# A change to a kernel

A Trainium2 kernel in raw Bass. Each change is traced through the code before it is run; then its result is given, and at the end why.

## The inputs

From the reference program:

~~~python
kernel_name = 'mk_recurrent_d4_jaxref_r8_c3e849'
~~~

The reference program's inputs, by name, type and shape:

~~~text
L0_attn_hidden_states: float32 [16, 256, 128]
L0_attn_alpha: float32 [1, 1, 128]
L0_attn_fc_w: float32 [128, 128]
L0_attn_fc_b: float32 [128]
L0_attn_fc_r_w: float32 [128, 128]
L0_attn_fc_r_b: float32 [128]
L0_attn_fc_i_w: float32 [128, 128]
L0_attn_fc_i_b: float32 [128]
L0_attn_fc_gate_w: float32 [128, 128]
L0_attn_fc_gate_b: float32 [128]
L0_attn_norm_w: float32 [128]
L0_attn_norm2_w: float32 [128]
L0_attn_mlp_gate_w: float32 [384, 128]
L0_attn_mlp_gate_b: float32 [384]
L0_attn_mlp_fc_w: float32 [384, 128]
L0_attn_mlp_fc_b: float32 [384]
L0_attn_out_w: float32 [128, 384]
L0_attn_out_b: float32 [128]
L0_ffn_wqkv: float32 [2, 128, 1536]
L0_ffn_q_scale: float32 [2, 64]
L0_ffn_k_scale: float32 [2, 64]
L0_ffn_wo: float32 [2, 512, 128]
L0_ffn_ln_g: float32 [2, 128]
L0_ffn_ln_b: float32 [2, 128]
L0_ffn_w1: float32 [2, 128, 682]
L0_ffn_b1: float32 [2, 682]
L0_ffn_w2: float32 [2, 341, 128]
L0_ffn_b2: float32 [2, 128]
L1_attn_w_attn: float32 [384, 128]
L1_attn_w_proj: float32 [128, 128]
L1_ffn_Wg: float32 [128, 8]
L1_ffn_bg: float32 [8]
L1_ffn_W1: float32 [8, 128, 512]
L1_ffn_b1: float32 [8, 512]
L1_ffn_W2: float32 [8, 512, 128]
L1_ffn_b2: float32 [8, 128]
L2_attn_Wqa: float32 [128, 64]
L2_attn_Wqb: float32 [64, 128]
L2_attn_Wkva: float32 [128, 32]
L2_attn_Wkvb: float32 [32, 64]
L2_attn_Wout: float32 [128, 128]
L2_attn_bout: float32 [128]
L2_ffn_W1: float32 [512, 128]
L2_ffn_b1: float32 [512]
L2_ffn_W2: float32 [128, 512]
L2_ffn_b2: float32 [128]
L3_attn_W_kv: float32 [128, 32]
L3_attn_g_kv: float32 [32]
L3_attn_W_kdec: float32 [32, 128]
L3_attn_W_vdec: float32 [32, 128]
L3_attn_W_q: float32 [128, 64]
L3_attn_W_qdec: float32 [64, 128]
L3_attn_W_krope: float32 [128, 512]
L3_attn_W_qrope: float32 [64, 512]
L3_attn_W_o: float32 [128, 128]
L3_ffn_w_freq_real: float32 [128, 128]
L3_ffn_w_freq_imag: float32 [128, 128]
L3_ffn_bias: float32 [128]
~~~

## The kernel

This version passes the check below. Parts that the changes do not touch are left out, as marked.

~~~python
from contextlib import ExitStack
import numpy as np
import concourse.bass as bass
from concourse import mybir
ALU = mybir.AluOpType
ACT = mybir.ActivationFunctionType
AX = mybir.AxisListType
F32 = mybir.dt.float32
BF16 = mybir.dt.bfloat16
I32, U32 = mybir.dt.int32, mybir.dt.uint32
P = 128
B, L = 16, 256
N = B * L
TILE = 512
NT = N // TILE
U = 4
H16, D8 = 16, 8
HP = H16 // 2
KEY_LAG, VALUE_ROW, RING = 4, 2, 4
# ... lines 20 to 23 left out
NEXP, EH = 8, 512
# ... lines 25 to 52 left out
    fr = (t[:, None] * inv[None, :]).astype(np.float32).astype(np.float64).T
    base = (half.astype(np.float64) + 0.4 * D64) / (1.4 * D64)
# ... lines 55 to 57 left out
        both = -0.5 * np.concatenate([sign * a, a], 0).T
# ... lines 59 to 63 left out
    fr = np.outer(np.arange(L, dtype=np.float32), inv).astype(np.float32).astype(np.float64)
# ... lines 65 to 69 left out
    fr = np.outer(np.arange(L, dtype=np.float32), inv).astype(np.float32).astype(np.float64)
# ... lines 71 to 89 left out
    rows = np.stack([hi, mid, lo]).reshape(3, -1)
# ... lines 91 to 93 left out
    at, where = 0, {}
# ... lines 95 to 125 left out
        at, width = where[name]
# ... lines 127 to 142 left out
def layer_norm(k, call, src, dst, shift=False, affine=None, gate=None, jobs=()):
    nc, s = k.nc, k.s
    base = call * NT
    cols = lambda t: slice(t * TILE, (t + 1) * TILE)
    places, bank, col = [], 6, 0
# ... lines 148 to 159 left out
        block = ctx.enter_context(nc.Block())
        if shift or gate is not None:
            @block.gpsimd
            def _(pool):
                if shift:
                    rows = hs[64:128, :, :].rearrange("p u (b l) -> p (u b) l", l=L)
                    nc.gpsimd.memset(rows[:, :, 0:1], 0.0).then_inc(s.ln_zero, 1)
                    pool.wait_ge(s.ln_zero, k.shifts + 1)
                for t in range(NT):
                    if shift:
                        pool.wait_ge(s.ln_free, base + t + 1)
                        nc.gpsimd.tensor_copy(hs[0:64, t % U, :], src[0:64, cols(t)]).then_inc(s.ln_copied, 1)
                    else:
                        pool.wait_ge(s.gate_times, gate * NT + t + 1)
                        nc.gpsimd.tensor_tensor(src[:, cols(t)], src[:, cols(t)], k.Y[:, cols(t)], ALU.add
                                                ).then_inc(s.gate_added, 1)
# ... lines 176 to 198 left out
        def _(act):
            if gate is not None:
                for t in range(NT):
                    nc.scalar.activation(k.Y[:, cols(t)], k.Y[:, cols(t)], ACT.Silu).then_inc(s.silu, 1)
            def square(t):
                act.wait_ge(s.ln_centred, base + t + 1)
                nc.scalar.activation(sq[:, t % U, :], k.ps[:, t % U, :], ACT.Square).then_inc(s.ln_squared, 1)
            def rsqrt(t):
                act.wait_ge(s.ln_var, base + t + 1)
                nc.scalar.activation(rs[:, t % U, :], k.ps[:, U + t % U, :], ACT.Abs_reciprocal_sqrt, bias=k.eps5[:, 0:1]
                                     ).then_inc(s.ln_rstd, 1)
            def square_root(t):
                act.wait_ge(s.ln_rstd, base + t + 1)
                nc.scalar.activation(y2[:, t % U, :], rs[:, t % U, :], ACT.Square).then_inc(s.ln_rstd2, 1)
            norm_steps(act, (0, square), (2, rsqrt), (2, square_root))
# ... lines 214 to 250 left out
def rms_norm(k, call, src, dst, weight, rows=P, mean="mean", before=None):
    nc, s = k.nc, k.s
    base = call * NT
    cols = lambda t: slice(t * TILE, (t + 1) * TILE)
# ... lines 255 to 259 left out
        block = ctx.enter_context(nc.Block())
        x = lambda t: k.ps[0:rows, t % U, :] if before else src[:, cols(t)]
        @block.tensor
        def _(pe):
            def product(t):
                if before:
                    pe.wait_ge(s.rms_free, base + t + 1)
                    nc.tensor.matmul(k.ps[0:rows, t % U, :], before[0], before[1][:, cols(t)], start=True, stop=True
                                     ).then_inc(s.rms_product, 1)
            def square_mean(t):
                pe.wait_ge(s.rms_squared, base + t + 1)
                nc.tensor.matmul(k.ps[0:rows, U + t % U, :], k.cf(mean, rows=rows, n=rows), sq[0:rows, t % U, :],
                                 start=True, stop=True).then_inc(s.rms_mean, 1)
            norm_steps(pe, (0, product), (1, square_mean))
        @block.scalar
        def _(act):
            def square(t):
                act.wait_ge(s.rms_free, base + t + 1)
                if before:
                    act.wait_ge(s.rms_product, t + 1)
                nc.scalar.activation(sq[0:rows, t % U, :], x(t), ACT.Square).then_inc(s.rms_squared, 1)
            def rsqrt(t):
                act.wait_ge(s.rms_mean, base + t + 1)
                nc.scalar.activation(rs[0:rows, t % U, :], k.ps[0:rows, U + t % U, :], ACT.Abs_reciprocal_sqrt,
                                     bias=k.eps6[0:rows, 0:1]).then_inc(s.rms_rstd, 1)
            def square_root(t):
                act.wait_ge(s.rms_rstd, base + t + 1)
                nc.scalar.activation(y2[0:rows, t % U, :], rs[0:rows, t % U, :], ACT.Square).then_inc(s.rms_rstd2, 1)
            norm_steps(act, (0, square), (2, rsqrt), (2, square_root))
# ... lines 289 to 304 left out
def double_norm(k, call, rms_call, src, mid, dst, weight, rows=P, mean="mean", before=None, gate=None, jobs=(), load=None, ready=None):
    nc, s, ps = k.nc, k.s, k.ps
    base, rbase = call * NT, rms_call * NT
    cols = lambda t: slice(t * TILE, (t + 1) * TILE)
    places, bank, col = [], 6, 0
# ... lines 310 to 322 left out
        sb = lambda n, shape: ctx.enter_context(nc.sbuf_tensor(f"dn_{n}{call}", shape, F32))
# ... lines 324 to 326 left out
        block = ctx.enter_context(nc.Block())
        if load is not None:
            @block.sync
            def _(sp):
                sp.dma_start(load[0][:], load[1]).then_inc(s.load_late, 16)
        if gate is not None:
            @block.gpsimd
            def _(pool):
                for t in range(NT):
                    pool.wait_ge(s.gate_times, gate * NT + t + 1)
                    nc.gpsimd.tensor_tensor(src[:, cols(t)], src[:, cols(t)], k.Y[:, cols(t)], ALU.add).then_inc(s.gate_added, 1)
# ... lines 338 to 440 left out
def feed_forward(k, call, units, src, chunks, gate_w, gate_b, value_w, value_b, out_w, out_b, resid, dst):
    nc, s = k.nc, k.s
    nch = len(chunks)
    base = call * NT
    RH = 3 if value_w else 4
    with ExitStack() as ctx:
        gl = ctx.enter_context(nc.sbuf_tensor(f"ff_gl{call}", [P, RH, TILE], F32))
        hid = ctx.enter_context(nc.sbuf_tensor(f"ff_hid{call}", [P, RH, TILE], F32))
        block = ctx.enter_context(nc.Block())
# ... lines 450 to 480 left out
        def _(act):
            with act.Fori(0, NT // U) as turn:
                i = turn * U
                for n, (u, c) in enumerate(seq):
                    lo, w = chunks[c]
                    unit = units + i * nch + n
                    act.wait_ge(s.ff_gate, unit + 1)
                    if value_w:
                        act.wait_ge(s.ff_value_used, unit + 1)
                        to = gl[0:w, n % RH, :]
                    else:
                        act.wait_ge(s.ff_hid_used, unit + 1)
                        to = hid[0:w, n % RH, :]
                    g = nc.scalar.activation(to, k.ps[0:w, n % RH, :], ACT.Gelu, bias=gate_b(c, w))
                    g.then_inc(s.ff_gelu, 1)
# ... lines 496 to 523 left out
    XN, S, Y = k.XN, k.S, k.Y
# ... lines 525 to 527 left out
    sp = outer.enter_context(nc.sbuf_tensor("mix_sp", [P, 6], F32))
    with ExitStack() as ctx:
        ig = ctx.enter_context(nc.sbuf_tensor("mix_i", [P, 2, TILE], F32))
        block = ctx.enter_context(nc.Block())
        @block.tensor
        def _(pe):
            with pe.Fori(0, NT // 2) as turn:
                i = turn * 2
                for u in range(2):
                    pe.wait_ge(s.mix_used, i + u + 1)
                    for n, name in enumerate(("fr", "fi", "fc")):
                        nc.tensor.matmul(k.ps[:, 2 * n + u, :], w(name), Hb[:, tok(i + u)], start=True, stop=True
                                         ).then_inc(s.mix_product, 1)
        @block.scalar
        def _(act):
            nc.scalar.activation(sp[:, 0:1], w("alpha"), ACT.Abs).then_inc(s.sp_step, 1)
            act.wait_ge(s.sp_step, 1)
            nc.scalar.activation(sp[:, 1:2], sp[:, 0:1], ACT.Exp, scale=-1.0).then_inc(s.sp_step, 1)
            act.wait_ge(s.sp_step, 2)
            nc.scalar.activation(sp[:, 2:3], sp[:, 1:2], ACT.Ln, bias=k.cf("ones", n=1)).then_inc(s.sp_step, 1)
            with act.Fori(0, NT // 2) as turn:
                i = turn * 2
                for u in range(2):
                    act.wait_ge(s.mix_product, 3 * (i + u) + 2)
                    nc.scalar.activation(R[:, tok(i + u)], k.ps[:, u, :], ACT.Sigmoid, bias=w("fr_b"))
                    nc.scalar.activation(ig[:, u, :], k.ps[:, 2 + u, :], ACT.Sigmoid, bias=w("fi_b")
                                         ).then_inc(s.mix_sigmoid, 1)
        @block.vector
        def _(dve):
            nc.vector.tensor_scalar(sp[:, 3:4], w("alpha"), 0.0, None, ALU.max).then_inc(s.sp_max, 1)
            dve.wait_ge(s.sp_max, 1)
            dve.wait_ge(s.sp_step, 3)
            nc.vector.tensor_tensor(sp[:, 5:6], sp[:, 3:4], sp[:, 2:3], ALU.add).then_inc(s.sp_max, 1)
            dve.wait_ge(s.sp_max, 2)
            nc.vector.tensor_scalar(sp[:, 4:5], sp[:, 5:6], -8.0, None, ALU.mult).then_inc(s.sp_coef, 1)
            with dve.Fori(0, NT // 2) as turn:
                i = turn * 2
                for u in range(2):
                    dve.wait_ge(s.mix_sigmoid, i + u + 1)
                    dve.wait_ge(s.mix_product, 3 * (i + u) + 3)
                    nc.vector.scalar_tensor_tensor(out=Uv[:, tok(i + u)], in0=k.ps[:, 4 + u, :], scalar=w("fc_b"),
                                                   in1=ig[:, u, :], op0=ALU.add, op1=ALU.mult).then_inc(s.mix_used, 1)
# ... lines 570 to 572 left out
        block = ctx.enter_context(nc.Block())
        @block.tensor
        def _(pe):
            for t in range(NT):
                nc.tensor.matmul(k.ps[:, t, :], w("gate"), Hb[:, t * TILE:(t + 1) * TILE], start=True, stop=True
                                 ).then_inc(s.gate_product, 1)
        @block.scalar
        def _(act):
            act.wait_ge(s.sp_coef, 1)
            for c in range(NC):
                cols = slice(c * 2 * TILE, (c + 1) * 2 * TILE)
                nc.scalar.activation(R[:, cols], R[:, cols], ACT.Exp, scale=sp[:, 4:5]).then_inc(s.decay, 1)
            for c in range(NC):
                act.wait_ge(s.decay2, c + 1)
                nc.scalar.activation(a2[:, c, :], a2[:, c, :], ACT.Sqrt, scale=-1.0, bias=k.cf("ones", n=1)
                                     ).then_inc(s.keep, 1)
            for t in range(NT):
                act.wait_ge(s.gate_product, t + 1)
                nc.scalar.activation(GT[:, t * TILE:(t + 1) * TILE], k.ps[:, t, :], ACT.Gelu, bias=w("gate_b")
                                     ).then_inc(s.gate_ready, 1)
        @block.gpsimd
        def _(pool):
            for c in range(NC):
                cols = slice(c * 2 * TILE, (c + 1) * 2 * TILE)
                pool.wait_ge(s.decay, c + 1)
                nc.gpsimd.tensor_tensor(a2[:, c, :], R[:, cols], R[:, cols], ALU.mult).then_inc(s.decay2, 1)
            for t in range(NT):
                cols = slice(t * TILE, (t + 1) * TILE)
                pool.wait_ge(s.gated, t + 1)
                nc.gpsimd.tensor_tensor(Uv[:, cols], Uv[:, cols], XN[:, cols], ALU.add).then_inc(s.hs2, 1)
# ... lines 603 to 623 left out
def every_row(step, tail, slots):
    for i in range(B + tail):
        step(i, i % slots)
def done(i, lag):
    return min(max(i - lag + 1, 0), B) if isinstance(i, int) else i - lag + 1
def live(i, lag):
    return not isinstance(i, int) or 0 <= i - lag < B
LA_GROUPS = 2
def local_attention(k, layer, w, rope, X0, Yd):
    nc, s, ps = k.nc, k.s, k.ps
    row0 = layer * B
    QSLOTS, VSLOTS, MSLOTS = 4, 3, 2
# ... lines 636 to 638 left out
    with ExitStack() as ctx:
        sb = lambda n, shape, dt=F32: ctx.enter_context(nc.sbuf_tensor(f"la{layer}_{n}", shape, dt))
# ... lines 641 to 643 left out
        V = sb("v", [P, VSLOTS, NB, 4, D64])
# ... lines 645 to 667 left out
        block = ctx.enter_context(nc.Block())
# ... lines 669 to 797 left out
                    m = nc.tensor.matmul(ps[:, 1, 0:L], w("wo", c * P, P), oT[:, c, :], start=(c == 0), stop=(c == 3))
# ... lines 799 to 1005 left out
def quad_attention(k, call, scale, stack_rows, rounds, product_at, value_from, value_w, out_w, out_b, make):
    nc, s, ps = k.nc, k.s, k.ps
    slots = 4
    row0 = call * B
    rd0, sd0, md0 = k.rounds, k.stack_dmas, k.max_dmas
    with ExitStack() as ctx:
        sb = lambda n, shape, dt=F32: ctx.enter_context(nc.sbuf_tensor(f"at{call}_{n}", shape, dt))
        a = Core()
        a.row0, a.rd0, a.slots = row0, rd0, slots
# ... lines 1015 to 1017 left out
        SCORE, KEYED, VALUE, BACK = 3, 4, 5, 6
        KEY_LAG, VALUE_LAG = 5, 7
# ... lines 1020 to 1033 left out
        V = sb("v", [P, slots, 2, 8, 64])
# ... lines 1035 to 1046 left out
        block = ctx.enter_context(nc.Block())
# ... lines 1048 to 1101 left out
        def _(pe):
# ... lines 1103 to 1185 left out
            def keyed(i, n, x):
                row, p = KEYED + (x < KEY_LAG), (x - KEY_LAG) % HP
# ... lines 1188 to 1216 left out
            def step(i, n):
                for x in range(HP):
# ... lines 1219 to 1222 left out
                    if x % 2 == 1:
                        row = KEYED + (x < VALUE_LAG)
# ... lines 1225 to 1242 left out
        def _(act):
            a.act_init(act)
            def step(i, n):
                b = row0 + i
                for x in range(HP):
# ... lines 1248 to 1251 left out
                    row = KEYED + (x < KEY_LAG)
# ... lines 1253 to 1264 left out
                    if live(i, VALUE_ROW) and x == 2:
# ... lines 1266 to 1271 left out
                        to = V[:, (n - VALUE_ROW) % slots, :, :, :].rearrange("p q i (s c) -> p (q i s) c", c=32)
                        nc.scalar.copy(to[:, :, 0:D8], ps[:, 0, L:2 * L].rearrange("p (g d) -> p g d", d=D8)
                                       ).then_inc(s.at_vread, 1)
                    if live(i, BACK) and x == 3:
                        act.wait_ge(s.at_out, b - BACK + 1)
                        to = k.S[:, bass.ds((i - BACK) * L, L)]
# ... lines 1278 to 1281 left out
                        m.then_inc(s.at_stored, 1)
# ... lines 1283 to 1287 left out
        def _(dve):
            nc.vector.memset(a.Ks[:], 1.0).then_inc(s.at_zeroed, 1)
            def step(i, n):
                b = row0 + i
                for x in range(HP):
# ... lines 1293 to 1314 left out
                    if live(i, VALUE) and x == 7:
# ... lines 1316 to 1321 left out
                        nc.vector.tensor_tensor(ot[:].rearrange("p q (g s d) -> p (q g) s d", s=2, d=D8),
                                                each[:, :, 0:16].rearrange("p g (s d) -> p g s d", d=D8),
# ... lines 1324 to 1330 stand in the diff
    rd0, sd0, md0 = k.rounds, k.stack_dmas, k.max_dmas
    with ExitStack() as ctx:
        sb = lambda n, shape, dt=F32: ctx.enter_context(nc.sbuf_tensor(f"at{call}_{n}", shape, dt))
        a = Core()
        a.row0, a.rd0, a.slots = row0, rd0, slots
        make(a, sb)
        nm = 2
        last = stack_rows + 1
        xv = sb("xv", [value_from[0], slots, L])
        a.Qs = sb("qs", [P, slots, HP * L], a.dtype)
        a.Ks = sb("ks", [P, slots, HP * L], a.dtype)
        V = sb("v", [P, slots, 4, HP, 32])
# ... lines 1343 to 1355 left out
        KEYED = (((0, 0), (3, 256)), ((1, 0), (2, 192)))
        block = ctx.enter_context(nc.Block())
        @block.sync
        def _(sp):
# ... lines 1360 to 1362 left out
            def step(i, n):
# ... lines 1364 to 1370 left out
                if live(i, 1):
# ... lines 1372 to 1376 left out
                    for dst, src in a.stack_loads(nr):
                        sp.dma_start(dst, src).then_inc(s.at_stacked, 16)
                if live(i, 0):
                    a.wait_parts(sp, i)
                    if live(i, slots):
# ... lines 1382 to 1388 stand in the diff
            nc.gpsimd.memset(V[:], 0.0).then_inc(s.at_init, 1)
            pool.wait_ge(s.at_init, 4 * call + 2)
# ... lines 1391 to 1394 left out
            def step(i, n):
# ... lines 1396 to 1398 left out
                if live(i, VALUE_ROW - 1):
                    if live(i, VALUE_ROW - 1 + slots):
# ... lines 1401 to 1406 stand in the diff
            def earlier(i, x):
                if 6 <= i < B:
                    return
                at_least(pe, s.at_turned, row0 + done(i - (x <= 0), 5))
                at_least(pe, s.at_mt, row0 + done(i - (x <= 1), 3))
                at_least(pe, s.at_stored, row0 + done(i - (x <= 2), 5))
                at_least(pe, s.at_vread, row0 + done(i - (x <= 4), VALUE_ROW))
            def product(i, n, r):
                at_least(pe, s.at_used, rd0 + rounds * i + max(r - 1, 0))
# ... lines 1416 to 1424 left out
            def value_rows(i, n):
                earlier(i, 4)
                pe.wait_ge(s.at_fetched, row0 + done(i, VALUE_ROW))
# ... lines 1428 to 1448 left out
            def output(i):
# ... lines 1450 to 1452 left out
                nc.tensor.matmul(ps[:, 0, 0:L], out_w, oT[:], start=True, stop=True).then_inc(s.at_out, 1)
            def stacks(n, h, e, rows):
                r, c = slice(64 * e, 64 * e + rows), slice(h * L, (h + 1) * L)
                return a.Qs[r, n, c], a.Ks[r, n, c]
            def masks(bank, name, first, apart):
                for c in range(2):
                    for e in range(2):
                        r = slice(64 * e, 64 * e + 64)
                        out = ps[64 * c:64 * c + 64, bank + e, first:first + 2 * apart].rearrange("p (b t) -> p b t", b=2)[:, :, 0:64]
                        rows = k.cb(name, 64 * e, 64)[r, :].unsqueeze(1).to_broadcast([64, 2, 64])
                        m = nc.tensor.matmul(out, k.cb("ident", 64 * e, 64)[r, :], rows, start=False, stop=True,
                                             skip_group_check=True)
# ... lines 1465 to 1470 stand in the diff
                for j, col in SCORED[x % 2]:
                    for c in range(2):
                        for e in range(2):
                            q, kk = stacks(n, x // 2 * 2 + c, e, stack_rows)
# ... lines 1475 to 1492 left out
            def values(i, n, half, blocks):
# ... lines 1494 to 1497 left out
                for j in blocks:
                    unit = 0 if j in (0, 3) else 1
                    col = dict(KEYED[unit])[j]
                    for e in range(2):
                        for g in range(2):
                            to = 32 * (2 * e + g)
# ... lines 1504 to 1508 left out
            def step(i, n):
                for x in range(HP):
                    if live(i, 2):
                        scores(i - 2, (n - 2) % slots, x)
                    row = 3 + (x < KEY_LAG)
# ... lines 1514 to 1521 left out
                    if live(i, 0) and x in product_at:
                        product(i, n, product_at[x])
                    if live(i, VALUE_ROW) and x == 4:
                        value_rows(i, (n - VALUE_ROW) % slots)
                    if live(i, 4) and x == 7:
# ... lines 1527 to 1532 stand in the diff
            a.act_init(act)
            def step(i, n):
                b = row0 + i
                for x in range(HP):
# ... lines 1537 to 1540 left out
                    row = 3 + (x < KEY_LAG)
                    if live(i, row):
# ... lines 1543 to 1558 left out
                    if live(i, VALUE_ROW) and x == 4:
# ... lines 1560 to 1565 left out
                        to = V[:, (n - VALUE_ROW) % slots, :, :, :].rearrange("p j g c -> p (j g) c")
                        for c in range(2):
                            half = slice(64 * c, 64 * c + 64)
# ... lines 1569 to 1574 stand in the diff
            nc.vector.memset(a.Ks[:], 1.0).then_inc(s.at_zeroed, 1)
            def step(i, n):
                b = row0 + i
                for x in range(HP):
                    if live(i, 2):
# ... lines 1580 to 1585 left out
                        for j, col in SCORED[x % 2]:
                            m = nc.vector.tensor_reduce(m2[:, r, j, x // 2:HP:4], ps[:, 2:4, col:col + 64 * (j + 1)], AX.X,
                                                        ALU.max, negate=True)
                        m.then_inc(s.at_max, 1)
                    if live(i, 0):
                        a.vector_round(dve, i, n, x)
# ... lines 1592 to 1601 stand in the diff
                        at_least(dve, s.at_back, b - 4)
                        each = ps[:, 0, :].rearrange("p (g c) -> p g c", c=32)
                        nc.vector.reciprocal(rec[:], each[:, :, 16:18]).then_inc(s.at_rec, 1)
                        dve.wait_ge(s.at_rec, b - 3)
                        wide = [P, 16, 2, D8]
# ... lines 1607 to 1612 stand in the diff
def split_stacks(k, a, sb, name):
    nc, s = k.nc, k.s
# ... lines 1615 to 1617 left out
    scr = nc.dram_tensor(f"scratch_{name}", (a.slots, 9, P, L), BF16)
    def scratch_stores(i):
        to = scr[i % a.slots].rearrange("c p t -> p c t")
        part = a.parts[:, i % 2]
        again = lambda m, times: part[:, m:m + 1, L:2 * L].to_broadcast([P, times, L])
        return [(to[:, 0:3], part[:, :, 0:L]), (to[:, 3:6], again(0, 3)), (to[:, 6:8], again(1, 2)),
# ... lines 1624 to 1634 left out
    def leading(act, i, src):
        at_least(act, s.at_scratch, 64 * (a.row0 + i - 1))
        nc.scalar.copy(a.parts[:, i % 2, 0, :], src).then_inc(s.at_hi, 1)
# ... lines 1638 to 1648 left out
def alibi_attention(k, w, alibi, moe):
    nc, s, ps = k.nc, k.s, k.ps
    def make(a, sb):
# ... lines 1652 to 1663 left out
        def load(sp):
            for j, c, r in parts:
                sp.dma_start(k.Y[r, 0:half], alibi[j][:, c * half:(c + 1) * half]).then_inc(s.alibi_loaded, 16)
# ... lines 1667 to 1675 left out
        def cast(act):
            act.wait_ge(s.alibi_loaded, 64)
            nc.scalar.copy(rows16[:], k.Y[:, 0:half]).then_inc(s.alibi_cast, 1)
# ... lines 1679 to 1683 left out
        def act_round(act, i, n, x):
            if x == 4:
                act.wait_ge(s.at_product, a.rd0 + i + 1)
# ... lines 1687 to 1690 left out
        def vector_round(dve, i, n, x):
            if x == 4:
                a.rest(dve, i, ps[:, 0, :]).then_inc(s.at_res, 1)
                dve.wait_ge(s.at_res, a.row0 + i + 1)
                nc.vector.sem_inc(s.at_used, 1)
        a.vector_round = vector_round
    quad_attention(k, 0, float(1 / np.sqrt(8.0)), 54, 1, {4: (0,)}, (P, k.XN), w("wv"), w("wo"), None, make)
def rope8_attention(k, w, fold):
    nc, s, ps = k.nc, k.s, k.ps
    def make(a, sb):
# ... lines 1701 to 1708 left out
        def vector_round(dve, i, n, x):
            if x in (4, 5):
                r = x - 4
                dve.wait_ge(s.at_product, a.rd0 + 2 * i + r + 1)
                at_least(dve, s.at_sum, 2 * i + r - 1)
                nc.vector.tensor_tensor(ta[:, r, :], ps[:, 0, 0:L], w("cos"), ALU.mult)
                nc.vector.tensor_tensor(tb[:, r, :], ps[:, 0, L:2 * L], w("sin"), ALU.mult).then_inc(s.at_used, 1)
# ... lines 1716 to 1718 left out
        def pool_round(pool, i, n, x):
            if live(i, 0) and x in (5, 6):
                r = x - 5
                pool.wait_ge(s.at_used, a.rd0 + 2 * i + r + 1)
# ... lines 1723 to 1727 left out
        def act_round(act, i, n, x):
            if x == 6:
                act.wait_ge(s.at_sum, 2 * i + 2)
                a.leading(act, i, tq[:].rearrange("p a t -> p (a t)"))
            if x == 7:
# ... lines 1733 to 1739 stand in the diff
        a.dtype = F32
        a.scratched = lambda rows: 64 * a.row0 + 32 * rows
        ta, tb = sb("ta", [P, 2, 2 * L]), sb("tb", [P, 2, 2 * L])
        qk = sb("parts", [P, 2, 5, L])
        scr = nc.dram_tensor("scratch_latent", (a.slots, 2, 5 * P, L), F32)
# ... lines 1745 to 1752 left out
        def wait_parts(sp, i):
            sp.wait_ge(s.at_content, i + 1)
            sp.wait_ge(s.at_sum, 2 * B + 4 * (i + 1))
        a.wait_parts = wait_parts
        def product(i, r):
# ... lines 1758 to 1763 left out
            src = fold[:, P:5 * P] if r < 3 else w("kr")
# ... lines 1765 to 1767 left out
        def act_round(act, i, n, x):
            if x == 2:
                act.wait_ge(s.at_product, a.rd0 + 5 * i + 1)
# ... lines 1771 to 1773 left out
        def vector_round(dve, i, n, x):
            if x == 3:
                dve.wait_ge(s.at_content, i + 1)
                nc.vector.sem_inc(s.at_used, 1)
            p = PRODUCTS.get(x, 0)
            if p > 0:
                c, e = (p - 1) % 2, p % 2
                dve.wait_ge(s.at_product, a.rd0 + 5 * i + p + 1)
# ... lines 1782 to 1786 left out
                nc.vector.tensor_tensor(tb[:, e, L:2 * L], two[:, 0, :], sin[:, L:2 * L], ALU.mult).then_inc(s.at_used, 1)
        a.vector_round = vector_round
        def pool_round(pool, i, n, x):
            p = PRODUCTS.get(x, 0)
            if live(i, 0) and p > 0:
                c, e = (p - 1) % 2, p % 2
                pool.wait_ge(s.at_used, a.rd0 + 5 * i + p + 1)
                if p == 1:
                    at_least(pool, s.at_scratch, a.scratched(i))
# ... lines 1796 to 1802 stand in the diff
    XT = NCH + NEXP - 1
    XN, tokens = k.XN, k.Y
# ... lines 1805 to 1811 left out
    at = sb("at", [P, NCH, NEXP])
# ... lines 1813 to 1821 left out
    tiles = sb("tiles", [P, NEXP])
# ... lines 1823 to 1835 left out
    def sp_step(sp, i, weights):
        if i == 1:
            sp.dma_start(k.w2b[:], weights[1]).then_inc(s.load_moe, 16)
        if i == B - 1:
            sp.wait_ge(s.moe_scattered, 16 * NCH)
            sp.dma_start(k.Y[:], weights[0]).then_inc(s.load_moe, 16)
# ... lines 1842 to 1878 left out
            nc.tensor.matmul(ps[:, 2, n:2 * n], k.cf("before"), flat, start=True, stop=True
                             ).then_inc(s.moe_prefix, 1)
# ... lines 1881 to 1889 left out
    def dve_step(dve, i):
        n = NCH * NEXP
        wide = [P, NCH, NEXP]
        if i == FIRST:
# ... lines 1894 to 1898 left out
            nc.vector.tensor_reduce(best[:], gs[:], AX.X, ALU.max).then_inc(s.moe_hot, 1)
# ... lines 1900 to 1942 left out
def experts(k, g):
    nc, s, ps = k.nc, k.s, k.ps
# ... lines 1945 to 1952 left out
    with ExitStack() as ctx:
        sb = lambda n, shape, dt=F32: ctx.enter_context(nc.sbuf_tensor(f"moe_{n}", shape, dt))
# ... lines 1955 to 1964 left out
        with nc.Block() as block:
            @block.sync
            def _(sp):
                sp.wait_ge(s.moe_scattered, 16 * g.NCH)
                for j in range(2):
                    sp.dma_start(xs[:, cuts[j]:cuts[j + 1], :], g.by_tile(g.sorted_in, cuts[j], cuts[j + 1])
                                 ).then_inc(s.moe_sorted, 16)
                    sp.wait_ge(s.moe_sorted, 16 * (j + 1))
                for lo, hi in ((0, XT - 16), (XT - 16, XT - 4), (XT - 4, XT)):
                    sp.wait_ge(s.moe_stored, hi)
                    sp.dma_start(g.by_tile(sorted_out, lo, hi), ys[:, lo:hi, :]).then_inc(s.moe_kept, 16)
                sp.wait_ge(s.moe_kept, 48)
            @block.gpsimd
            def _(pool):
                pool.wait_ge(s.load_moe, 32)
                pool.wait_ge(s.moe_place, 2)
                for t in range(XT):
                    e = chosen(pool, t)
                    at_least(pool, s.moe_hidden, t - 2)
                    nc.gpsimd.tensor_copy(w1[:, t % 3, :], W1[:, bass.ds(e * EH, EH)]).then_inc(s.moe_fetched, 1)
            @block.tensor
            def _(pe):
# ... lines 1987 to 1989 left out
                def step(i):
                    if has(i, 1):
# ... lines 1992 to 1996 left out
                        for c in range(NHC):
                            mm = nc.tensor.matmul(ps[:, 2 + t % 2, c * P:(c + 1) * P], w1[:, t % 3, c * P:(c + 1) * P],
# ... lines 1999 to 2004 left out
                    if has(i, 3):
# ... lines 2006 to 2008 left out
                        for c in range(NHC):
                            mm = nc.tensor.matmul(ps[:, 6 + t % 2, 0:P], hT[:, t % 2, c * P:(c + 1) * P],
# ... lines 2011 to 2015 left out
            def _(act):
                def step(i):
                    if has(i, 0):
                        act.wait_ge(s.moe_turned, i + 1)
                        at_least(act, s.moe_hidden, i - 1)
                        nc.scalar.copy(xT[:, i % 2, :], ps[:, i % 2, 0:P]).then_inc(s.moe_features, 1)
                    if has(i, 1):
                        t = i - 1
                        act.wait_ge(s.moe_biased, t + 1)
                        at_least(act, s.moe_out, t - 1)
                        nc.scalar.activation(hT[:, t % 2, :], hr[:, t % 2, :], ACT.Relu).then_inc(s.moe_relu, 1)
                for i in range(XT + 1):
                    step(i)
            @block.vector
            def _(dve):
# ... lines 2031 to 2033 left out
                def step(i):
# ... lines 2035 to 2050 left out
def gathered_norm(k, call, g, dst, gate, load, jobs):
    nc, s, ps = k.nc, k.s, k.ps
    base = call * NT
    cols = lambda t: slice(t * TILE, (t + 1) * TILE)
    GR, HALF = 4, NT // 2
    places, bank, col = [], 6, 0
# ... lines 2057 to 2065 left out
    with ExitStack() as ctx:
        sb = lambda n, shape: ctx.enter_context(nc.sbuf_tensor(f"gn_{n}", shape, F32))
        rows = sb("rows", [P, g.NCH, P])
# ... lines 2069 to 2071 left out
        block = ctx.enter_context(nc.Block())
        @block.sync
        def _(sp):
            sp.dma_start(load[0][:], load[1]).then_inc(s.load_late, 16)
        @block.gpsimd
        def _(pool):
            for c in range(g.NCH):
                t = c // GR
                gathered = (s.moe_gathered0, s.moe_gathered1)[t % 2]
                if c % GR == 0:
                    at_least(pool, gathered, 16 * GR * (t // 2))
                nc.gpsimd.indirect_dma_start(rows[:, c, :], None, g.sorted_out,
                                             bass.IndirectOffsetOnAxis(k.place_i[:, c:c + 1], 0)).then_inc(gathered, 16)
        @block.tensor
        def _(pe):
# ... lines 2087 to 2097 left out
            def centre(t):
# ... lines 2099 to 2102 left out
                nc.tensor.matmul(middle(t), k.cf("centre"), k.X[:, cols(t)], start=True, stop=True).then_inc(s.ln_centred, 1)
# ... lines 2104 to 2123 left out
        def _(act):
            def swish(t):
                act.wait_ge(s.moe_back, NT + t + 1)
                nc.scalar.activation(k.Y[:, cols(t)], ps[:, 2 + t % 2, :], ACT.Silu).then_inc(s.silu, 1)
# ... lines 2128 to 2138 left out
            for half in range(2):
                tiles = range(half * HALF, (half + 1) * HALF)
# ... lines 2141 to 2149 left out
        def _(dve):
            def folded():
                dve.wait_ge(s.fold, k.folds)
                for (out, a, b), at in zip(jobs, places):
                    nc.vector.tensor_copy(out, at).then_inc(s.folded, 1)
            def gated(t):
                dve.wait_ge(s.silu, gate * NT + t + 1)
                nc.vector.tensor_tensor(k.Y[:, cols(t)], k.S[:, cols(t)], k.Y[:, cols(t)], ALU.mult).then_inc(s.gate_times, 1)
                dve.wait_ge(s.gate_times, gate * NT + t + 1)
                nc.vector.tensor_tensor(k.X[:, cols(t)], k.X[:, cols(t)], k.Y[:, cols(t)], ALU.add).then_inc(s.gate_added, 1)
# ... lines 2160 to 2170 left out
            for half in range(2):
                tiles = range(half * HALF, (half + 1) * HALF)
# ... lines 2173 to 2178 left out
def ternary(k, call, wt):
    nc, s, ps = k.nc, k.s, k.ps
    n = 512
    with ExitStack() as ctx:
# ... lines 2183 to 2186 left out
        block = ctx.enter_context(nc.Block())
# ... lines 2188 to 2204 left out
            nc.vector.sem_inc(s.tern, 1)
        @block.tensor
# ... lines 2207 to 2257 stand in the diff
        self.load_const = new("load_const")
        self.load_l0a = new("load_l0a")
# ... lines 2260 to 2346 left out
        self.at_used = new("at_used")
# ... lines 2348 to 2363 left out
        self.at_stored = new("at_stored")
# ... lines 2365 to 2400 left out
        self.fold = new("fold")
        self.folded = new("folded")
        self.lin_product = new("lin_product")
        self.silu = new("silu")
        self.gate_times = new("gate_times")
        self.gate_added = new("gate_added")
        self.out_stored = new("out_stored")
def program(nc, x, cast, conf, rope0, alibi_q, alibi_k, l0a, l0f0, l0f1, l1, moe, moeb, l2, l3, out):
    with ExitStack() as ctx:
# ... lines 2410 to 2412 left out
        sb = lambda n, shape, dt=F32: ctx.enter_context(nc.sbuf_tensor(n, shape, dt))
        k.X, k.XN, k.S, k.Y = (sb(n, [P, N]) for n in ("x", "xn", "s", "y"))
# ... lines 2415 to 2418 left out
        k.ps = ctx.enter_context(nc.psum_tensor("ps", [P, 8, TILE], F32))
# ... lines 2420 to 2422 left out
        with stack:
            new = lambda n, shape, dt=F32: stack.enter_context(nc.sbuf_tensor(n, shape, dt))
            f0, f1, r0 = new("w_l0f0", [P, W_L0F[1]]), new("w_l0f1", [P, W_L0F[1]]), new("w_l0t", [P, W_L0T[1]])
            with nc.sbuf_tensor("w_l0a", [P, W_L0A[1]], F32) as a0:
                with nc.Block() as block:
                    @block.sync
                    def _(sp):
                        sp.dma_start(conft[:], conf).then_inc(s.load_const, 16)
                        for t in range(4):
                            cols = slice(t * N // 4, (t + 1) * N // 4)
                            sp.dma_start(k.X[:, cols], x[:, cols]).then_inc(s.load_x, 16)
                        sp.dma_start(raw, cast).then_inc(s.load_const, 16)
                        sp.dma_start(a0[:], l0a).then_inc(s.load_l0a, 16)
                        sp.dma_start(r0[:], rope0).then_inc(s.load_l0f, 16)
                        sp.dma_start(f0[:], l0f0).then_inc(s.load_l0f, 16)
                        sp.dma_start(f1[:], l0f1).then_inc(s.load_l0f, 16)
                        sp.wait_ge(s.load_x, 64)
                    @block.vector
                    def _(dve):
                        nc.vector.memset(k.eps5[:], 1e-5).then_inc(s.credit, 1)
                        nc.vector.memset(k.eps6[:], 1e-6).then_inc(s.credit, 1)
                        nc.vector.sem_inc(s.ln_free, U)
                        nc.vector.sem_inc(s.rms_free, U)
                        nc.vector.sem_inc(s.ff_gelu, CREDIT)
                        nc.vector.sem_inc(s.ff_value_used, CREDIT)
                        nc.vector.sem_inc(s.ff_hid_used, CREDIT)
                        nc.vector.sem_inc(s.ff_out_used, 2)
                        nc.vector.sem_inc(s.mix_used, 2)
                        dve.wait_ge(s.load_const, 32)
                        nc.vector.tensor_copy(castt[:], raw).then_inc(s.credit, 1)
# ... lines 2453 to 2460 left out
                def _(sp):
                    sp.wait_ge(s.load_l0f, 48)
            hid = k.XN
            for layer, t in enumerate((f0, f1)):
                w = pack(t, W_L0F[0])
                src = k.XN if layer == 0 else k.Y
# ... lines 2467 to 2478 left out
                def _(sp):
                    sp.dma_start(t1[:], l1).then_inc(s.load_late, 16)
                    sp.wait_ge(s.load_late, 16)
# ... lines 2482 to 2484 left out
        with ExitStack() as inner:
            t2 = inner.enter_context(nc.sbuf_tensor("w_l2", [P, W_L2[1]], F32))
            fold = inner.enter_context(nc.sbuf_tensor("l2_fold", [P, 5, P], F32))
            w2 = pack(t2, W_L2[0])
            qa, kva = w2("qaT", rows=64), w2("kvaT", rows=32)
            gathered_norm(k, 4, k.moe, k.XN, 1, (t2, l2),
                          jobs=[(fold[:, 0, :], qa, w2("qb", rows=64)), (fold[:, 1, :], qa, w2("qbr", rows=64)),
                                (fold[:, 2, :], kva, w2("kb", rows=32)), (fold[:, 3, :], kva, w2("kbr", rows=32)),
                                (fold[:, 4, :], kva, w2("vb", rows=32))])
            rope8_attention(k, w2, fold)
            ternary(k, 0, w2("f1"))
            ternary(k, 1, w2("f2"))
            feed_forward(k, 3, NT * 9, k.XN, [(c * P, P) for c in range(4)], lambda lo, n: w2("f1", lo, n),
                         lambda c, n: w2("f1b", c, 1), None, None, lambda c, n: w2("f2", c * P, P), w2("f2b"), None, k.Y)
        with ExitStack() as inner:
            t3 = inner.enter_context(nc.sbuf_tensor("w_l3", [P, W_L3[1]], F32))
            fold = inner.enter_context(nc.sbuf_tensor("l3_fold", [P, 5 * P], F32))
            w3 = pack(t3, W_L3[0])
            qa = w3("qT", rows=64)
# ... lines 2504 to 2517 stand in the diff
        at, n = where[0][name]
        a = np.asarray(a)
        a = a.reshape(a.shape[0], -1)
        assert a.shape[1] == n, (name, a.shape, n)
        packed[:a.shape[0], at:at + n] = a
    return packed
def chunked(a, rows=P):
    return a.reshape(-1, rows, a.shape[1]).transpose(1, 0, 2).reshape(rows, -1)
# ... lines 2526 to 2528 left out
    out, at = [], 0
# ... lines 2530 to 2533 left out
def kernel(**inputs):
# ... lines 2535 to 2583 left out
    packs["l3"] = lay(W_L3, wkv=a["W_kv"], gkv=col(a["g_kv"]), kd=a["W_kdec"][:, DH], vd=a["W_vdec"][:, BLOCK_V], qT=a["W_q"].T,
                      qd=a["W_qdec"][:, DH], qr=a["W_qrope"][:, dh32], kr=a["W_krope"][:, dh32], wo=a["W_o"][BLOCK_O, :],
                      fr=f["w_freq_real"], fi=f["w_freq_imag"], fb=col(f["bias"]),
# ... lines 2587 to 2593 left out
~~~

## The check

Each version is built for the chip and then run in the instruction-level simulator with its race detector on. The run must end, and the outputs must be finite and agree with the reference within bounds. A version can fail by a data race, a semaphore race, a deadlock, NaN or inf, wrong values, a read of memory that it has not written, or a refusal by the build. The simulator fills memory that was never written with NaN and refuses most reads of bytes that still belong to an earlier tile.

## Change 1, to the kernel above

~~~diff
--- before.py
+++ after.py
@@ -1324,7 +1324,7 @@
                                                 rec[:].unsqueeze(3).to_broadcast(wide), ALU.mult).then_inc(s.at_divided, 1)
                 a.dve_side(dve, i)
             every_row(step, BACK, slots)
-def row_attention(k, call, scale, stack_rows, rounds, product_at, value_from, value_w, out_w, out_b, make):
+def row_attention(k, call, scale, stack_rows, rounds, product_at, value_from, value_w, out_w, make):
     nc, s, ps = k.nc, k.s, k.ps
     slots = 3
     row0 = call * B
@@ -1382,7 +1382,10 @@
                         at_least(sp, s.at_stacked, 16 * (sd0 + nst * (i - slots + 1)))
                     for dst, src in a.scratch_stores(n):
                         sp.dma_start(dst, src).then_inc(s.at_scratch, 16)
-            every_row(step, 5, slots)
+                if live(i, 6):
+                    a.store_row(sp, i - 6)
+            every_row(step, 6, slots)
+            sp.wait_ge(s.out_stored, 16 * B)
         @block.gpsimd
         def _(pool):
             nc.gpsimd.memset(m2[:], 0.0).then_inc(s.at_init, 1)
@@ -1401,6 +1404,8 @@
                         at_least(pool, s.at_vprod, row0 + r - slots + 1)
                     nc.gpsimd.tensor_copy(xv[:, nr, :], value_from[1][0:value_from[0], bass.ds(r * L, L)]
                                           ).then_inc(s.at_fetched, 1)
+                if live(i, 5):
+                    a.add_row(pool, i - 5)
             every_row(step, 5, slots)
         @block.tensor
         def _(pe):
@@ -1465,6 +1470,8 @@
                 return m
             def scores(i, n, x):
                 u = HP * (row0 + i) + x
+                if i == 0 and x == 0:
+                    a.linear_read(pe)
                 if x == 0:
                     pe.wait_ge(s.at_stacked, 16 * (sd0 + nst * (i + 1)))
                 at_least(pe, s.at_max, u)
@@ -1527,6 +1534,8 @@
                         turn(i)
                     if live(i, 4) and x in VALUES:
                         values(i - 4, (n - 4) % slots, *VALUES[x])
+                if i == 1:
+                    a.linear(pe)
             every_row(step, 5, slots)
         @block.scalar
         def _(act):
@@ -1569,6 +1578,8 @@
                             m = nc.scalar.copy(to[half, :, D8 * c:D8 * (c + 1)],
                                                ps[half, 0, 0:L].rearrange("p (g d) -> p g d", d=D8))
                         m.then_inc(s.at_vread, 1)
+                if i == 1:
+                    a.gates(act)
             every_row(step, 5, slots)
         @block.vector
         def _(dve):
@@ -1592,10 +1603,7 @@
                     if live(i, 5) and x == 2:
                         dve.wait_ge(s.at_out, b - 4)
                         to = k.S[:, bass.ds((i - 5) * L, L)]
-                        if out_b is None:
-                            m = nc.vector.tensor_copy(to, ps[:, 0, 0:L])
-                        else:
-                            m = nc.vector.tensor_scalar(to, ps[:, 0, 0:L], out_b, None, ALU.add)
+                        m = nc.vector.tensor_tensor(to, ps[:, 0, 0:L], to, ALU.mult)
                         m.then_inc(s.at_stored, 1)
                     if live(i, 4) and x == 7:
                         dve.wait_ge(s.at_turn, b - 3)
@@ -1607,6 +1615,8 @@
                         nc.vector.tensor_tensor(ot[:].rearrange("p q (g s d) -> p (q g) s d", s=2, d=D8),
                                                 each[:, :, 0:16].rearrange("p g (s d) -> p g s d", d=D8),
                                                 rec[:].unsqueeze(3).to_broadcast(wide), ALU.mult).then_inc(s.at_divided, 1)
+                if i == 1:
+                    a.fold_copies(dve)
             every_row(step, 5, slots)
 def nothing(*_):
     pass
@@ -1733,7 +1743,7 @@
                 a.middle(act, i)
         a.act_round = act_round
     quad_attention(k, 1, float(D8 ** -0.5), 48, 2, {4: (0,), 5: (1,)}, (P, k.XN), fold[:, 4, :], w("wo"), w("bo"), make)
-def latent_attention(k, w, fold, kvn):
+def latent_attention(k, w, fold, kvn, out):
     nc, s, ps = k.nc, k.s, k.ps
     PRODUCTS = {2: 0, 3: 1, 5: 2, 6: 3, 7: 4}
     def make(a, sb):
@@ -1796,7 +1806,53 @@
                 nc.gpsimd.tensor_tensor(qk[:, (p - 1) // 2, 1 + c:4 + c:2, :], ta[:, e, :].rearrange("p (a t) -> p a t", a=2),
                                         tb[:, e, :].rearrange("p (a t) -> p a t", a=2), ALU.add).then_inc(s.at_sum, 1)
         a.pool_round = pool_round
-    row_attention(k, 2, float(40.0 ** -0.5), 40, 5, PRODUCTS, (32, kvn), w("vd", rows=32), w("wo"), None, make)
+        AT, M = sb("at", [P, 2, P]), sb("m", [P, P])
+        folds = k.folds
+        k.folds += 3
+        tiles = [6, 7, 1, 4, 5, 6, 7, 1]
+        GATES = 3 * NT
+        def linear(pe):
+            for j, pairs in enumerate(((("fr", "dc"), ("fi", "ds")), (("fi", "dc"), ("fr", "dsn")))):
+                for e, (one, other) in enumerate(pairs):
+                    m = nc.tensor.matmul(ps[:, 2, j * P:(j + 1) * P], w(one), w(other), start=(e == 0), stop=(e == 1))
+                m.then_inc(s.fold, 1)
+            pe.wait_ge(s.folded, folds + 2)
+            for e, other in enumerate(("dcm", "dsm")):
+                m = nc.tensor.matmul(ps[:, 3, 0:P], AT[:, e, :], w(other), start=(e == 0), stop=(e == 1))
+            m.then_inc(s.fold, 1)
+            pe.wait_ge(s.folded, folds + 3)
+            pe.wait_ge(s.at_used, a.rd0 + 5 * 2)
+            for t in range(NT):
+                if t >= 5:
+                    pe.wait_ge(s.silu, GATES + (t - 4 if tiles[t] in (6, 7, 1) else t))
+                nc.tensor.matmul(ps[:, tiles[t], :], M[:], k.XN[:, t * TILE:(t + 1) * TILE], start=True, stop=True
+                                 ).then_inc(s.lin_product, 1)
+        def linear_read(pe):
+            pe.wait_ge(s.silu, GATES + NT)
+        a.linear, a.linear_read = linear, linear_read
+        def fold_copies(dve):
+            for j in range(2):
+                dve.wait_ge(s.fold, folds + j + 1)
+                nc.vector.tensor_copy(AT[:, j, :], ps[:, 2, j * P:(j + 1) * P]).then_inc(s.folded, 1)
+            dve.wait_ge(s.fold, folds + 3)
+            nc.vector.tensor_copy(M[:], ps[:, 3, 0:P]).then_inc(s.folded, 1)
+        a.fold_copies = fold_copies
+        def gates(act):
+            for t in range(NT):
+                act.wait_ge(s.lin_product, t + 1)
+                nc.scalar.activation(k.S[:, t * TILE:(t + 1) * TILE], ps[:, tiles[t], :], ACT.Silu, bias=w("fb")
+                                     ).then_inc(s.silu, 1)
+        a.gates = gates
+        def add_row(pool, r):
+            row = slice(r * L, (r + 1) * L)
+            pool.wait_ge(s.at_stored, a.row0 + r + 1)
+            nc.gpsimd.tensor_tensor(k.X[:, row], k.X[:, row], k.S[:, row], ALU.add).then_inc(s.gate_added, 1)
+        a.add_row = add_row
+        def store_row(sp, r):
+            sp.wait_ge(s.gate_added, GATES + r + 1)
+            sp.dma_start(out[:, r * L:(r + 1) * L], k.X[:, r * L:(r + 1) * L]).then_inc(s.out_stored, 16)
+        a.store_row = store_row
+    row_attention(k, 2, float(40.0 ** -0.5), 40, 5, PRODUCTS, (32, kvn), w("vd", rows=32), w("wo"), make)
 def routing(k, w, sb):
     nc, s, ps = k.nc, k.s, k.ps
     NCH = N // P
@@ -2207,51 +2263,6 @@
         def _(pe):
             pe.wait_ge(s.tern, 8 * call + 1)
             nc.tensor.matmul(ps[:, 0, 0:1], k.cf("mean"), part[:, 0:1], start=True, stop=True).then_inc(s.tern_mean, 1)
-def fold_products(k, sem, jobs):
-    nc, ps = k.nc, k.ps
-    done = k.folds
-    k.folds += len(jobs)
-    with nc.Block() as block:
-        @block.tensor
-        def _(pe):
-            for j, (out, pairs) in enumerate(jobs):
-                m, n = out.shape[0], out.shape[-1]
-                for e, (a, b) in enumerate(pairs):
-                    mm = nc.tensor.matmul(ps[0:m, j, 0:n], a, b, start=(e == 0), stop=(e == len(pairs) - 1))
-                mm.then_inc(k.s.fold, 1)
-        @block.vector
-        def _(dve):
-            for j, (out, pairs) in enumerate(jobs):
-                m, n = out.shape[0], out.shape[-1]
-                dve.wait_ge(k.s.fold, done + j + 1)
-                nc.vector.tensor_copy(out, ps[0:m, j, 0:n]).then_inc(k.s.folded, 1)
-def gated_linear(k, call, weight, bias, src, out):
-    nc, s, ps = k.nc, k.s, k.ps
-    base = call * NT
-    cols = lambda t: slice(t * TILE, (t + 1) * TILE)
-    with nc.Block() as block:
-        @block.tensor
-        def _(pe):
-            for t in range(NT):
-                nc.tensor.matmul(ps[:, t, :], weight, src[:, cols(t)], start=True, stop=True).then_inc(s.lin_product, 1)
-        @block.scalar
-        def _(act):
-            for t in range(NT):
-                act.wait_ge(s.lin_product, t + 1)
-                nc.scalar.activation(k.Y[:, cols(t)], ps[:, t, :], ACT.Silu, bias=bias).then_inc(s.silu, 1)
-        @block.vector
-        def _(dve):
-            for t in range(NT):
-                dve.wait_ge(s.silu, base + t + 1)
-                nc.vector.tensor_tensor(k.Y[:, cols(t)], k.S[:, cols(t)], k.Y[:, cols(t)], ALU.mult).then_inc(s.gate_times, 1)
-                dve.wait_ge(s.gate_times, base + t + 1)
-                nc.vector.tensor_tensor(k.X[:, cols(t)], k.X[:, cols(t)], k.Y[:, cols(t)], ALU.add).then_inc(s.gate_added, 1)
-        @block.sync
-        def _(sp):
-            for t in range(NT):
-                sp.wait_ge(s.gate_added, base + t + 1)
-                sp.dma_start(out[:, cols(t)], k.X[:, cols(t)]).then_inc(s.out_stored, 16)
-            sp.wait_ge(s.out_stored, 16 * NT)
 class Signals:
     def __init__(self, new):
         self.load_x = new("load_x")
@@ -2504,14 +2515,7 @@
             double_norm(k, 5, 2, k.X, k.XN, k.Y, w3("gkv", rows=32), rows=32, mean="mean32", before=w3("wkv"), gate=2,
                         jobs=[(fold[:, 0:P], qa, w3("qd", rows=64)), (fold[:, P:5 * P], qa, w3("qr", rows=64))],
                         load=(t3, l3))
-            latent_attention(k, w3, fold, k.Y)
-            with ExitStack() as dft:
-                AT = dft.enter_context(nc.sbuf_tensor("dft_at", [P, 2, P], F32))
-                M = dft.enter_context(nc.sbuf_tensor("dft_m", [P, P], F32))
-                fold_products(k, None, [(AT[:, 0, :], [(w3("fr"), w3("dc")), (w3("fi"), w3("ds"))]),
-                                        (AT[:, 1, :], [(w3("fi"), w3("dc")), (w3("fr"), w3("dsn"))])])
-                fold_products(k, None, [(M[:], [(AT[:, 0, :], w3("dcm")), (AT[:, 1, :], w3("dsm"))])])
-                gated_linear(k, 3, M[:], w3("fb"), k.XN, out)
+            latent_attention(k, w3, fold, k.Y, out)
 def lay(where, **parts):
     packed = np.zeros((P, where[1]), np.float32)
     for name, a in parts.items():
~~~

### Trace

1. The hunks, in order.
   - `row_attention` loses `out_b`.
   - The sync queue gains `a.store_row(sp, i - 6)`, a tail of 6 and a wait for `out_stored` of 16*B = 256.
   - The pool queue gains `a.add_row(pool, i - 5)`.
   - `scores` gains `a.linear_read(pe)` at i = 0, x = 0.
   - PE, ACT and DVE gain `linear`, `gates` and `fold_copies` at the end of step 1.
   - The output copy becomes a multiply of `ps[:, 0, 0:L]` with `k.S`, in place.
   - `latent_attention` gains AT [P,2,128], M [P,128], PSUM banks 2, 3, 6, 7, 1, 4, 5, and semaphores `fold`, `folded`, `lin_product`, `silu`, `gate_added`, `out_stored`.
   - `fold_products` and `gated_linear` go, with their blocks and waits.

2. Signature and operands. The only printed `row_attention` call drops its None, so the arguments line up. The new multiply has one PSUM input and one SBUF input with an SBUF output, legal on the Vector engine. `add_row` uses only SBUF operands, so GpSimd never touches PSUM. The Silu reads PSUM and writes SBUF fp32. The AT and M writes and the M product output of 512 fp32 columns fit their places. AT and M add 1.5 KiB per partition, and the old code held the same pair after attention; the total cannot be formed.

3. Counter bases. `GATES` = 3*8 = 24. The removed `gated_linear` had call 3, hence the same base of 24 for both `silu` and `gate_added`. `store_row(r)` waits for 24+r+1, and `add_row(r)` increments once per row: row 0 gives 25, row 15 gives 40. `out_stored` receives 16 DMAs of 16, total 256, and the only wait asks for the full total. This closes.

4. Does the PE tile loop overwrite an unread bank? `tiles = [6,7,1,4,5,6,7,1]`. t = 0..4 use five different banks. t = 5 (bank 6) waits for silu 24+1, which is tile 0 read; t = 6 (bank 7) waits for 26; t = 7 (bank 1) waits for 27, tile 2 read. ACT reads tile t only after `lin_product` t+1. Each reuse is closed by its silu wait. The waits in the `else t` arm are never taken for t = 5..7.

5. Do row products still sit in those banks? `pe.wait_ge(s.at_used, a.rd0 + 5 * 2)` asks for all ten rounds of rows 0 and 1. DVE posts five per row in steps 0 and 1, before `fold_copies`, so the wait is both satisfiable and covering. Scores begin at i = 2, after `linear` on the PE queue. The value rows and turns begin later still.

6. Is `k.S` ready when the multiply reads it? ACT writes S in eight tiles. `linear_read` makes PE wait for silu 32 before the first score. DVE multiplies row 0 at step 5 after `at_out` of row 0, which PE issues after that wait. So S is ordered through PE. `add_row(r)` waits for `at_stored` r+1 before it reads S and X; the row ranges are disjoint between rows.

7. Can the new queue waits make a cycle? At step 5 the pool does its rounds and the fetch first, then waits for `at_stored` row 0. DVE posts it at step 5, x = 2, needing `at_out` row 0. PE needs for that values fetched and stacks loaded in earlier steps, and copies by ACT in the same step, none of which waits for the pool's add. Sync at step 6 waits for row 0 added, posted at the end of pool step 5. Last trips: pool i = 20 adds row 15, sync i = 21 stores row 15. At the end of step 1, PE waits for DVE's `folded` and ACT's `silu`, and both have only step 1 work before theirs. No cycle is printed.

8. Now the fold products. PE runs, with no wait between j = 0 and j = 1:
   `m = nc.tensor.matmul(ps[:, 2, j * P:(j + 1) * P], w(one), w(other), start=(e == 0), stop=(e == 1))`, then `m.then_inc(s.fold, 1)`.
   j = 0 writes bank 2, columns 0..127, partitions 0..127. j = 1 writes bank 2, columns 128..255, on the same partitions.
   DVE runs `dve.wait_ge(s.fold, folds + j + 1)` and copies `ps[:, 2, j * P:(j + 1) * P]`. For j = 0 it starts at folds+1, which the end of the first group posts.

9. Does anything hold PE's second group until the first copy is over? The PE queue goes on at once to the two j = 1 matmuls; its first wait is `pe.wait_ge(s.folded, folds + 2)`, after both groups. Nor does DVE wait for the second group before its first copy: folds+1 is enough. So the DVE read of bank 2, columns 0..127, and the PE writes of bank 2, columns 128..255, are unordered in all four quadrants. The bytes differ, but the Trainium skill's "PSUM — Partial Sum Buffer" page says a TensorE write and a VectorE read in one bank and quadrant collide even at disjoint columns, and asks for guarding by bank × quadrant. This suspicion stays open as a fault.

10. How did the passing code handle this? The removed `fold_products` wrote `ps[0:m, j, 0:n]`: a bank per job, so the overlap was harmless. Where jobs are placed by bank and column, as in `gathered_norm`, DVE waits with `dve.wait_ge(s.fold, k.folds)` for all jobs before the first copy. The new code has packed columns together with a per-job wait.

11. Is the data otherwise right? j = 1 with start=True clears bank 2's written bits, not its data, and group 0 is already complete, so AT[:, 0] is not lost by the clear. M uses bank 3 after `folded` +2, and DVE copies it after `fold` +3 while PE waits for `folded` +3. That pair is ordered. The formula S·product then X+S matches the old silu·S then X+ result. Folds total 3, matching `k.folds += 3`.

12. Could the pair fall apart in time by luck? The DVE copy is released by the first group's completion, exactly when the second group's fp32 matmuls are next on PE. A race detector that orders by semaphores finds no edge either way. Apart from `linear_read`, the attention scores and softmax waits that follow were not changed in the printed lines; lines 1475 to 1492 and others are left out.

13. Weighing: tiles, S ordering, row tails and counters close. The one open place is bank 2 in step 1, met on every schedule and before any output row is computed. The forecast is a PSUM bank conflict between PE's second fold group and DVE's first copy.

Verdict before the run: it fails with a data race (chance of passing: 12 in 100).

### Result

The version failed with a data race.

~~~text
PsumBankConflict: PSUM bank conflict (core 0): DVE READ(ps) and the earlier PE WRITE(ps) both use PSUM bank 2, partitions 0-31, and nothing orders them: the earlier instruction is PE instruction #15322 and engine DVE is only synchronized with PE instructions through #15320.
Prior Instruction I-34933 :  PE Matmult out=[dt.float32@ps_set+1152:[[4096, 128], [1, 128]]] in=[dt.float32@w_l3_set+4001:[[4642, 128], [1, 128]], dt.float32@w_l3_set+4385:[[4642, 128], [1, 128]]] start_tensor_calc=False stop_tensor_calc=True tile_size=(128, 128) tile_position=(0, 0)  update:S[fold]++1
Current Instruction I-40401 : DVE TensorCopy wait:S[fold]>=8 out=[dt.float32@at2_at_set:[[256, 128], [1, 128]]] in=[dt.float32@ps_set+1024:[[4096, 128], [1, 128]]]  update:S[folded]++1
~~~

## Trying a fix

Step 9 found this fault. PE's write at ps_set+1152 is the last j = 1 matmul; DVE's read at ps_set+1024 is the j = 0 copy, waiting only for fold>=8, hence folds = 7. Requiring folds + 2 orders both groups before either copy.

~~~diff
--- before.py
+++ after.py
@@ -1833,5 +1833,5 @@
         def fold_copies(dve):
             for j in range(2):
-                dve.wait_ge(s.fold, folds + j + 1)
+                dve.wait_ge(s.fold, folds + 2)
                 nc.vector.tensor_copy(AT[:, j, :], ps[:, 2, j * P:(j + 1) * P]).then_inc(s.folded, 1)
             dve.wait_ge(s.fold, folds + 3)
~~~

Both copies now follow both fold groups, and PE already waits for both copies before the M product, so bank 2 is ordered in each direction. PE posts both increments without waiting for DVE, so no cycle forms; the third increment follows folded + 2, hence the wait. The remaining risk is a second fault the first one hid: the left-out row products and value lines may use one of the seven banks differently, or the added tensors may meet another ordering gap. Chance of passing: 80 in 100.

The patched version passed the check.

The patched version passed, in the simulator only and not on a chip. The run bears out that the fault goes when both fold groups end before the first copy. The patch cures the fault: bank 2 is shared, so the first copy and the second group need an order, and the patch gives them one. It gives up the first copy's overlap with the second group and keeps the rest of the change. The forecast's doubt about row products and value lines was a guess at left-out lines; no second fault showed.

## Why change 1 failed

The deciding rule is in the message, and the Trainium skill's PSUM page states it too: accesses by two engines to one bank and quadrant must be ordered, whatever the columns. Before the change `fold_products` needed no wait for the later job, since `ps[0:m, j, 0:n]` gave each job its own bank.

On a chip (not run) the page measures such a pair as `PSUM_COLLISION`, status 1004, with mostly wrong reads when the accesses overlap, and AT feeds M.

The trace in hindsight. The forecast of the trace was right. Steps 8 and 9 decided it, and both hold; step 10 named what protected the removed code. The recounts hold: GATES 24, silu waits 25, 26 and 27, five `at_used` increments per row, `out_stored` 256, and row 15 added at i = 20 and stored at i = 21. The patched version keeps the S, row-tail and counter lines, and the simulator raised nothing against them. Step 12 left lines 1475 to 1492 unseen; the verdict did not rest on them.

To carry over. When matmul results that had a PSUM bank each are packed into columns of one bank, check that each evacuation is ordered against the other groups' matmuls into the same bank and quadrant: either it waits for them, or they wait for it. A wait for its own group's increment alone does neither for a later group.
